# A change to a kernel

A Trainium2 kernel in raw Bass. Each change is traced through the code before it is run; then its result is given, and at the end why.

## The inputs

From the reference program:

~~~python
kernel_name = 'mk_decoder_preln_d4_seqx_r8_1f1ff6'
~~~

The reference program's inputs, by name, type and shape:

~~~text
x: float32 [8, 256, 128]
ctx_1024: float32 [8, 512, 128]
mask_BxSxS2_ik1: int32 [8, 256, 512]
mask_SxS2_ik0: int32 [256, 512]
L0_attn_wq: float32 [128, 1024]
L0_attn_wk_down: float32 [128, 64]
L0_attn_wv_down: float32 [128, 64]
L0_attn_wk_up: float32 [32, 128]
L0_attn_wv_up: float32 [32, 128]
L0_attn_wo: float32 [1024, 128]
L0_xattn_w_q: float32 [128, 128]
L0_xattn_w_k: float32 [128, 128]
L0_xattn_w_v: float32 [128, 128]
L0_xattn_w_o: float32 [128, 128]
L0_ffn_gate_w: float32 [16, 128]
L0_ffn_w1: float32 [16, 128, 512]
L0_ffn_w2: float32 [16, 512, 128]
L1_attn_Wq: float32 [8, 128, 16]
L1_attn_bq: float32 [8, 16]
L1_attn_Wk: float32 [8, 128, 16]
L1_attn_bk: float32 [8, 16]
L1_attn_Wv: float32 [8, 128, 16]
L1_attn_bv: float32 [8, 16]
L1_attn_Wc2q: float32 [8, 16, 8]
L1_attn_bc2q: float32 [8, 8]
L1_attn_Wo: float32 [128, 128]
L1_attn_bo: float32 [128]
L1_attn_g1: float32 [128]
L1_attn_beta1: float32 [128]
L1_attn_g2: float32 [128]
L1_attn_beta2: float32 [128]
L1_attn_W1: float32 [128, 512]
L1_attn_b1: float32 [512]
L1_attn_Wm: float32 [512, 8]
L1_attn_bm: float32 [8]
L1_attn_Wqo: float32 [8, 512]
L1_attn_bqo: float32 [512]
L1_attn_W2: float32 [512, 128]
L1_attn_b2: float32 [128]
L1_xattn_Wq: float32 [128, 128]
L1_xattn_bq: float32 [128]
L1_xattn_Wk: float32 [128, 128]
L1_xattn_bk: float32 [128]
L1_xattn_Wv: float32 [128, 128]
L1_xattn_bv: float32 [128]
L1_xattn_Wo: float32 [128, 128]
L1_xattn_bo: float32 [128]
L1_ffn_gate_query: float32 [16, 128]
L1_ffn_log_temp: float32 []
L1_ffn_w1: float32 [16, 128, 512]
L1_ffn_b1: float32 [16, 512]
L1_ffn_w2: float32 [16, 512, 128]
L1_ffn_b2: float32 [16, 128]
L2_attn_Wq: float32 [128, 1024]
L2_attn_Wkv: float32 [128, 512]
L2_attn_Wo: float32 [1024, 128]
L2_attn_bo: float32 [128]
L2_xattn_Wq: float32 [128, 128]
L2_xattn_bq: float32 [128]
L2_xattn_Wk: float32 [128, 128]
L2_xattn_bk: float32 [128]
L2_xattn_Wv: float32 [128, 128]
L2_xattn_bv: float32 [128]
L2_ffn_gate_w: float32 [8, 128]
L2_ffn_expert_gate: float32 [8, 352, 128]
L2_ffn_expert_up: float32 [8, 352, 128]
L2_ffn_expert_down: float32 [8, 128, 352]
L2_ffn_shared_gate: float32 [352, 128]
L2_ffn_shared_up: float32 [352, 128]
L2_ffn_shared_down: float32 [128, 352]
L3_attn_Wa: float32 [3072, 128]
L3_attn_Wout_w: float32 [128, 1024]
L3_attn_Wout_b: float32 [128]
L3_xattn_Wq: float32 [128, 128]
L3_xattn_bq: float32 [128]
L3_xattn_Wk: float32 [128, 128]
L3_xattn_bk: float32 [128]
L3_xattn_Wv: float32 [128, 128]
L3_xattn_bv: float32 [128]
L3_xattn_Wo: float32 [128, 128]
L3_xattn_bo: float32 [128]
L3_ffn_router_w: float32 [32, 128]
L3_ffn_router_b: float32 [32]
L3_ffn_weights1: float32 [32, 128, 32]
L3_ffn_bias1: float32 [32, 32]
L3_ffn_weights2: float32 [32, 32, 128]
L3_ffn_bias2: float32 [32, 128]
~~~

## The kernel

This version passes the check below. Parts that the changes do not touch are left out, as marked.

~~~python
import concourse.bass as bass
from concourse import mybir
from concourse.alu_op_type import AluOpType as ALU
from contextlib import ExitStack
import struct
import numpy as np
F32 = mybir.dt.float32
BF16 = mybir.dt.bfloat16
I32 = mybir.dt.int32
U32 = mybir.dt.uint32
ACT = mybir.ActivationFunctionType
AX = mybir.AxisListType.X
P = 128
B = 8
S = 256
# ... lines 16 to 26 left out
BANK = 512
# ... lines 28 to 33 left out
        self.sem, self.per_pass = sem, per_pass
# ... lines 35 to 63 left out
class Ahead:
    def __init__(self, nc, ctx, name, kept, w):
        self.kept, self.used, self.w, self.tiles, self.loads, self.own = kept, 0, w, {}, [], True
        self.sem = ctx.enter_context(nc.semaphore(name + "_weights_ahead"))
# ... lines 68 to 78 left out
    def load(self, eng):
        for dst, source in self.loads:
            eng.dma_start(dst, source).then_inc(self.sem, 16)
# ... lines 82 to 131 left out
def attention(nc, x_sb, const, w, cfg, ahead):
# ... lines 133 to 156 left out
    with ExitStack() as ctx:
        sb = lambda n, s, d=F32: ctx.enter_context(nc.sbuf_tensor(cfg["name"] + n, s, d))
        ps = lambda n, s, d=F32: ctx.enter_context(nc.psum_tensor(cfg["name"] + n, s, d))
        sem = Semaphores(nc, ctx, cfg["name"])
# ... lines 161 to 255 left out
        stage = [0 if n < early else later.get(it[0], 1) for n, it in enumerate(items)]
        full = [sem.step(f"full_{st}_", max(1, stage.count(st))) for st in range(5)]
        took = {(who, st): sem.step(f"{who}_took_{st}_", max(1, sum(i[2] == who and stage[n] == st for n, i in enumerate(items))))
                for who in ("act", "dve") for st in range(5)}
        def item(kind, which=0):
            return [n for n, i in enumerate(items) if i[0] == kind][which]
# ... lines 262 to 305 left out
        def order_by_parts():
            front = [("ln", 0), ("ln_rest", 0)]
            for n, it in enumerate(items):
# ... lines 309 to 330 left out
            for i, (kind, k) in enumerate(rear):
# ... lines 332 to 335 left out
                both += [(f[0], f[1], 1) for j, f in enumerate(front) if min(j * places // len(front), len(rear) - 1) == i]
            return both
        def order_by_slots():
# ... lines 339 to 347 left out
            first = {a: n for n, (kind, a, who) in enumerate(items) if kind == "s"}
# ... lines 349 to 357 left out
        both = order_by_slots() if small else order_by_parts()
# ... lines 359 to 361 left out
        bank_of, before = {}, {}
        for pos, (n, off) in enumerate(order):
# ... lines 364 to 406 left out
        with nc.Block() as block:
# ... lines 408 to 495 left out
            def _(dve):
                def masks_and_ready():
                    dve.wait_ge(ready, n_ready)
                    ahead.loaded(dve)
                    if masked and not mask_each:
                        dve.wait_ge(mask_loaded, 32)
                        for m, made_of in enumerate((mask_q[:], mask_k[:, 0])):
# ... lines 503 to 505 left out
                def step(kind, k, b, par):
# ... lines 507 to 515 left out
                    if kind == "ln_rest":
# ... lines 517 to 521 left out
                        if mask_each:
                            wait_step(dve, masks_in, b, 16)
                            two_back(dve, t_full, b)
                            for m, dst in enumerate((mask_q[:], mask_k[:, par])):
                                dve.tensor_scalar(dst.rearrange("p a b -> p (a b)"), mask_in[:, m, :], 1.0, MASKED_FINITE,
# ... lines 527 to 726 left out
            def _(pe):
                def step(kind, k, b, par):
# ... lines 729 to 854 left out
                    if kind in ("values", "values_first", "values_second"):
# ... lines 856 to 867 left out
                        for i, (col, t, q0, nq) in enumerate(pieces):
# ... lines 869 to 882 left out
                        if not small:
                            for i, (col, t, q0, nq) in enumerate(pieces):
# ... lines 885 to 915 left out
def attention_rows(nc, x_sb, const, w, cfg, ahead, follow):
    C, kd = cfg["chunks"], cfg["kd"]
    R = P // kd
# ... lines 919 to 926 left out
    P_RING, T_RING, SUM_RING = 2 * R, 3 * R, 4
# ... lines 928 to 962 left out
    number = {o: n for n, o in enumerate(items)}
# ... lines 964 to 972 left out
    with ExitStack() as ctx:
        sb = lambda n, s, d=F32: ctx.enter_context(nc.sbuf_tensor(name + n, s, d))
        ps = lambda n, s, d=F32: ctx.enter_context(nc.psum_tensor(name + n, s, d))
        sem = Semaphores(nc, ctx, name)
# ... lines 977 to 997 left out
        top = sb("top", [P, SUM_RING, R, QT])
# ... lines 999 to 1021 left out
        rotation_count = {o: n + 1 for n, o in enumerate(rotations)}
# ... lines 1023 to 1030 left out
        def projected(eng, o):
# ... lines 1032 to 1034 left out
            if kind == "q":
                dst = qT[:, par, k * 2:k * 2 + 2, :].rearrange("p c s -> p (c s)")
            elif kind == "k":
                dst = kT[:, par, k * 2:k * 2 + 2, :].rearrange("p c s -> p (c s)")
            elif vcols >= BANK:
                t, c0 = divmod(k * BANK, vcols)
                dst = v[:, par, t, c0:c0 + BANK]
            else:
                dst = v[:, par].rearrange("p t c -> p (t c)")
            return dst, bank[:, 0:dst.shape[1]], took[consumer[kind]]
# ... lines 1045 to 1049 left out
        with nc.Block() as block:
# ... lines 1051 to 1059 left out
            def _(pool):
                if out_bias:
                    ahead.loaded(pool)
                for o in order:
# ... lines 1064 to 1080 left out
                    if rope and kind in ("q", "k"):
                        r = rotation_count[o] - 1
                        pool.wait_ge(swap_done, r + 1)
                        dst = (qT if kind == "q" else kT)[:, b % 2, 2 * k:2 * k + 2, :]
                        pool.tensor_tensor(dst.rearrange("p c s -> p (c s)"), tilted[:, r % 2, 0, :], swapped[:, r % 2, :],
                                           ALU.add).then_inc(rotated, 1)
            @block.vector
            def _(dve):
                if rope:
                    ahead.loaded(dve)
                for o in order:
# ... lines 1092 to 1124 left out
                    elif kind in ("q", "k", "v") and consumer[kind] == "dve":
                        dst, src, took_it = projected(dve, o)
                        dve.tensor_copy(dst, src).then_inc(took_it, 1)
                    if kind == "max":
                        for n, c, j, slot in heads_of(b, k):
                            bank = ps_s[:, n % s_banks, :]
                            dve.wait_ge(s_full, n + 1)
                            if causal:
                                for t in range(QT):
                                    span = bank[:, S * t:S * t + keys_of(t)]
                                    last = dve.tensor_tensor_reduce(span, span, const["causal_min"][:, S - keys_of(t):S], 1.0, -2 * MASKED,
                                                                    ALU.add, ALU.min, accum_out=top[:, slot, j, t:t + 1])
                                last.then_inc(top_done, 1)
                            else:
                                dve.tensor_reduce(top[:, slot, j, :], bank.rearrange("p (t k) -> p t k", t=QT), AX,
# ... lines 1140 to 1161 left out
            def _(act):
                for o in order:
# ... lines 1164 to 1171 left out
                    if kind in ("q", "k", "v") and consumer[kind] == "act":
                        dst, src, took_it = projected(act, o)
                        act.activation(dst, src, ACT.Copy, scale=cfg["q_scale"] if kind == "q" else 1.0).then_inc(took_it, 1)
                    if kind == "exp":
                        for n, c, j, slot in heads_of(b, k):
# ... lines 1177 to 1179 left out
                            for t in range(QT):
                                last = act.activation(probs[:, n % P_RING, t, 0:keys_of(t)], ps_s[:, n % s_banks, S * t:S * t + keys_of(t)],
                                                      ACT.Exp, scale=-1.0, bias=top[:, slot, j, t:t + 1],
# ... lines 1183 to 1197 left out
            def _(pe):
                ahead.loaded(pe)
                for o in order:
# ... lines 1201 to 1269 left out
                    if kind == "values":
# ... lines 1271 to 1276 left out
                        for i, (col, kt, q0, nq) in enumerate(pieces):
# ... lines 1278 to 1291 left out
def attention_masked(nc, x_sb, const, w, name, ahead):
# ... lines 1293 to 1314 left out
    number = {o: n for n, o in enumerate(items)}
# ... lines 1316 to 1319 left out
    with ExitStack() as ctx:
        sb = lambda n, s, d=F32: ctx.enter_context(nc.sbuf_tensor(name + n, s, d))
        ps = lambda n, s, d=F32: ctx.enter_context(nc.psum_tensor(name + n, s, d))
        sem = Semaphores(nc, ctx, name)
# ... lines 1324 to 1332 left out
        top, sums, inverse = sb("top", [P, 2, QT]), sb("sums", [P, 2, QT]), sb("inverse", [P, 2, QT])
# ... lines 1334 to 1353 left out
        with nc.Block() as block:
# ... lines 1355 to 1379 left out
            def _(dve):
                for o in order:
# ... lines 1382 to 1408 left out
                    if kind == "max":
# ... lines 1410 to 1415 left out
                        dve.tensor_reduce(top[:, par, k:k + 1], bank, AX, ALU.min).then_inc(top_done, 1)
# ... lines 1417 to 1425 left out
            def _(act):
                for o in order:
# ... lines 1428 to 1444 left out
                    if kind == "exp":
# ... lines 1446 to 1448 left out
                        act.activation(probs[:, u % 3, :], ps_s[:, u % 4, :], ACT.Exp, scale=-1.0, bias=top[:, par, k:k + 1],
# ... lines 1450 to 1511 left out
def normalize_all(nc, x_sb, xn, xT, const, name, to_dram=(), stored=None, loads=()):
    with ExitStack() as ctx:
        sb = lambda n, s, d=F32: ctx.enter_context(nc.sbuf_tensor(name + n, s, d))
        sem = Semaphores(nc, ctx, name)
# ... lines 1516 to 1522 left out
        with nc.Block() as block:
# ... lines 1524 to 1552 left out
            def _(sp):
                for dst, s, landed in loads:
                    sp.dma_start(dst, s).then_inc(landed, 16)
                for what, dst in to_dram:
# ... lines 1557 to 1559 left out
                    sp.dma_start(dst.rearrange("(t p) d -> p t d", p=P), s[:]).then_inc(stored, 16)
        sem.clear()
def ffn_argmax_experts(nc, x_sb, const, w, cfg):
# ... lines 1563 to 1570 left out
    with ExitStack() as ctx:
        sb = lambda n, s, d=F32: ctx.enter_context(nc.sbuf_tensor(cfg["name"] + n, s, d))
        sem = Semaphores(nc, ctx, cfg["name"])
# ... lines 1574 to 1605 left out
        with nc.Block() as block:
            @block.sync
            def _(sp):
                sp.dma_start(w_r[:], w["w_r"]).then_inc(router_in, 16)
                sp.dma_start(b_r[:], w["b_r"].broadcast_to([P, E])).then_inc(router_in, 16)
                for dst, s in loads:
                    sp.dma_start(dst, s).then_inc(loaded, 16)
# ... lines 1613 to 1626 left out
            def _(dve):
                n_stat = 0
                for n in range(NT // LN_PART):
# ... lines 1630 to 1632 left out
                    for i, t in enumerate(part):
# ... lines 1634 to 1774 left out
def ffn_routed_experts(nc, x_sb, const, w, cfg, follow):
# ... lines 1776 to 1787 left out
    with ExitStack() as ctx:
        sb = lambda n, s, d=F32: ctx.enter_context(nc.sbuf_tensor(cfg["name"] + n, s, d))
        sem = Semaphores(nc, ctx, cfg["name"])
# ... lines 1791 to 1802 left out
        top = sb("top", [P, 4, NT])
# ... lines 1804 to 1843 left out
        with nc.Block() as block:
# ... lines 1845 to 1901 left out
            def _(dve):
                n_stat = 0
                for n in range(NT // LN_PART):
# ... lines 1905 to 1907 left out
                    for i, t in enumerate(part):
# ... lines 1909 to 1931 left out
                chain(dve.tensor_reduce(top[:, 0], lg, AX, ALU.max))
                chain(dve.tensor_tensor(logits[:], lg, spread(top[:, 0]), ALU.subtract))
                dve.wait_ge(exped, 1)
                chain(dve.tensor_reduce(top[:, 1], prob[:], AX, ALU.add))
                chain(dve.reciprocal(top[:, 1], top[:, 1]))
                chain(dve.tensor_tensor(prob[:], prob[:], spread(top[:, 1]), ALU.mult))
                for k in range(TOP):
                    chain(dve.tensor_reduce(top[:, 2 + k], prob[:], AX, ALU.max))
                    chain(dve.tensor_tensor(hot[:, k], prob[:], spread(top[:, 2 + k]), ALU.is_equal))
                    chain(dve.tensor_tensor(hot[:, k], hot[:, k], down, ALU.mult))
                    chain(dve.tensor_reduce(top[:, 0], hot[:, k], AX, ALU.max))
                    chain(dve.tensor_tensor(hot[:, k], hot[:, k], spread(top[:, 0]), ALU.is_equal))
# ... lines 1944 to 1978 left out
                chain(dve.tensor_tensor(top[:, 0], top[:, 2], top[:, 3], ALU.add))
                chain(dve.tensor_scalar(top[:, 0], top[:, 0], 1e-20, None, ALU.add))
                chain(dve.reciprocal(top[:, 0], top[:, 0]))
                for k in range(TOP):
                    chain(dve.tensor_tensor(top[:, 2 + k], top[:, 2 + k], top[:, 0], ALU.mult))
                def products(n):
                    for i, (c0, rows) in enumerate(parts):
# ... lines 1986 to 2019 left out
                for n in range(NT // PART):
                    dve.wait_ge(gathered[n], 16 * TOP)
                    for k in range(TOP):
                        if k >= 1:
                            dve.wait_ge(x_done, PART * (TOP * n + k))
                        for t in range(n * PART, (n + 1) * PART):
                            dve.scalar_tensor_tensor(x_sb[:, t, :], back[:, k, t, :], top[:, 2 + k, t:t + 1], x_sb[:, t, :], ALU.mult,
                                                     ALU.add).then_inc(x_done, 1)
            @block.scalar
            def _(act):
# ... lines 2030 to 2037 left out
                def gates(n):
                    for i, (c0, rows) in enumerate(parts):
# ... lines 2040 to 2057 left out
            def _(pe):
# ... lines 2059 to 2084 left out
                def hidden(n):
# ... lines 2086 to 2093 left out
                    for i, (c0, rows) in enumerate(parts):
# ... lines 2095 to 2100 left out
                def down(n):
# ... lines 2102 to 2105 left out
                    for a in range(2):
                        for i, (c0, rows) in enumerate(parts):
# ... lines 2108 to 2134 left out
def ffn_capacity_experts(nc, x_sb, const, w, cfg, follow):
    E, HID = 16, 512
    CAP = int(1.25 * NT * P / E)
# ... lines 2138 to 2142 left out
    with ExitStack() as ctx:
        sb = lambda n, s, d=F32: ctx.enter_context(nc.sbuf_tensor(cfg["name"] + n, s, d))
        sem = Semaphores(nc, ctx, cfg["name"])
# ... lines 2146 to 2187 left out
        with nc.Block() as block:
# ... lines 2189 to 2228 left out
            def _(dve):
# ... lines 2230 to 2239 left out
                for n in range(NT // LN_PART):
# ... lines 2241 to 2243 left out
                    for i, t in enumerate(part):
# ... lines 2245 to 2356 left out
                        keep_clock(pe, const, ps[:, 2, :], 100)
                    pe.wait_ge(slots_in[e // PART], 16)
                    if e >= 2:
                        pe.wait_ge(rows_out, e - 1)
                    for a in range(2):
                        last = pe.transpose(t_bank(e)[:, a * HALF:(a + 1) * HALF], slots[:, 2 * e + a, 0:P], const["ident"][0:HALF, 0:HALF])
                    last.then_inc(rows_turned, 1)
                def hidden(e):
                    pe.wait_ge(w_in[e // PART], 32 * PART)
                    pe.wait_ge(rows_out, e + 1)
                    for k in range(2):
                        if e >= 2:
                            pe.wait_ge(h_out, 2 * (e - 2) + k + 1)
                        for c in (2 * k, 2 * k + 1):
                            last = pe.matmul(h_bank(e, k)[:, (c % 2) * CAP:(c % 2 + 1) * CAP], w_1[:, e, c * P:(c + 1) * P],
                                             slotsT[:, e % 2, :], start=True, stop=True)
                        last.then_inc(h_full, 1)
                def back_to_model(e):
                    pe.wait_ge(h_out, 2 * e + 2)
                    if e >= 2:
                        pe.wait_ge(y_out, e - 1)
                    for a in range(2):
                        for c in range(HC):
                            last = pe.matmul(y_bank(e)[:, a * P:(a + 1) * P], hT[:, e % 2, c, a * HALF:(a + 1) * HALF], w_2[:, e, c, :],
                                             start=(c == 0), stop=(c == HC - 1))
                    last.then_inc(y_full, 1)
                turn(0)
                turn(1)
                hidden(0)
                for e in range(E):
                    if e + 2 < E:
                        turn(e + 2)
                    if e + 1 < E:
                        hidden(e + 1)
                    back_to_model(e)
        sem.clear()
def ffn_choosing_experts(nc, x_sb, const, w, cfg, follow):
    E, HID, CAP, ROUNDS = 16, 512, int(S * 2.0 / 16), 6
    W_RING, Y_RING, PART = 4, 4, 4
    HC = HID // P
    BQ = P // CAP
    J = B // BQ
    ROWS = J * P
    with ExitStack() as ctx:
        sb = lambda n, s, d=F32: ctx.enter_context(nc.sbuf_tensor(cfg["name"] + n, s, d))
        sem = Semaphores(nc, ctx, cfg["name"])
        xn = sb("xn", [P, NT, P])
        xT = sb("xT", [P, NT * P])
        xn_dram = nc.dram_tensor(cfg["name"] + "xn_dram", (NT * P, P), F32, kind="Internal").ap()
        sum_dram = [nc.dram_tensor(cfg["name"] + n, (NT * P, P), F32, kind="Internal").ap() for n in ("sum_even", "sum_odd")]
        w_r = sb("w_r", [P, E])
        temp = sb("temp", [P, 3])
        loaded, temp_in, stored = sem("loaded"), sem("temp_in"), sem("stored")
        normalize_all(nc, x_sb, xn, xT, const, cfg["name"] + "ln_", [("x", sum_dram[0]), ("xn", xn_dram)], stored,
                      [(w_r[:], w["w_r"], loaded), (temp[:, 0:1], w["log_temp"].broadcast_to([P, 1]), temp_in)])
        w_1 = sb("w_1", [P, W_RING, HID])
        w_2 = sb("w_2", [P, W_RING, HC, P])
        b_1 = sb("b_1", [P, E, HC])
        b_2 = sb("b_2", [1, E, P])
        blank = sb("blank", [P, NT, P])
        odd_sum = sb("odd_sum", [P, NT, P])
        by_token = sb("by_token", [P, QT * B, E])
        lowered = sb("lowered", [P, QT * B, E])
        exps = sb("exps", [P, QT * B, E])
        tok_small = sb("tok_small", [P, 3, QT * B])
        by_pair = sb("by_pair", [P, S])
        pair_exps = sb("pair_exps", [P, S])
        pair_small = sb("pair_small", [P, 4])
        aff = sb("aff", [P, 2, S])
        gates = sb("gates", [P, CAP])
        picks = sb("picks", [P, CAP], U32)
        picks_f = sb("picks_f", [P, 2, CAP])
        gate_col = sb("gate_col", [P, J, E])
        pick_col = sb("pick_col", [P, J, E], U32)
        rows = sb("rows", [P, E * J, P])
        rowsT = sb("rowsT", [P, 2, ROWS])
        hT = sb("hT", [P, 2, HC, ROWS])
        y = sb("y", [P, Y_RING, J, P])
        ps = ctx.enter_context(nc.psum_tensor(cfg["name"] + "ps", [P, 8, BANK], F32))
        start, logit_full = sem("start"), sem("logit_full")
# ... lines 2437 to 2443 stand in the diff
        w_in = [sem(f"w_in_{n}_") for n in range(W_RING)]
        biases, blanked, zeroed = sem("biases"), sem("blanked"), sem("zeroed")
        h_full, h_out, y_full, y_out = sem("h_full"), sem("h_out"), sem("y_full"), sem("y_out")
        even_back, odd_back, summed = sem("even_back"), sem("odd_back"), sem("summed")
        t_bank = lambda e: ps[:, 1 + e % 2, 0:ROWS]
        h_bank = lambda e, c: ps[:, 4 + 2 * (e % 2) + c // 2, (c % 2) * ROWS:(c % 2 + 1) * ROWS]
        y_bank = lambda e: ps[:, 3 * (e % 2), :]
        with nc.Block() as block:
            @block.sync
            def _(sp):
                sem.start(sp)
                sp.dma_start(b_1[:], w["b_1"].rearrange("e p c -> p e c")).then_inc(biases, 16)
                sp.dma_start(b_2[:], w["b_2"].rearrange("(a e) d -> a e d", a=1)).then_inc(biases, 16)
                for e in range(E):
                    if e >= W_RING:
                        sp.wait_ge(y_full, e - W_RING + 1)
                    sp.dma_start(w_1[:, e % W_RING, :], w["w_1"][e]).then_inc(w_in[e % W_RING], 16)
                    sp.dma_start(w_2[:, e % W_RING], w["w_2"][e]).then_inc(w_in[e % W_RING], 16)
                    if e == W_RING - 1:
                        sp.wait_ge(blanked, 1)
                        sp.dma_start(sum_dram[1].rearrange("(t p) d -> p t d", p=P), blank[:]).then_inc(zeroed, 16)
                        if follow is not None:
                            follow.load(sp)
                sp.wait_ge(scattered[0], 16 * J * (E // 2))
                sp.dma_start(x_sb[:], sum_dram[0].rearrange("(t p) d -> p t d", p=P)).then_inc(even_back, 16)
                sp.wait_ge(scattered[1], 16 * J * (E // 2))
                sp.dma_start(odd_sum[:], sum_dram[1].rearrange("(t p) d -> p t d", p=P)).then_inc(odd_back, 16)
# ... lines 2471 to 2477 stand in the diff
                        pool.indirect_dma_start(rows[:, e * J + j, :], None, xn_dram,
                                                bass.IndirectOffsetOnAxis(ap=pick_col[:, j, e:e + 1], axis=0)).then_inc(
                                                    gathered[e // PART], 16)
                pool.wait_ge(zeroed, 16)
                for e in range(E):
                    if e >= 2:
                        pool.wait_ge(scattered[e % 2], 16 * J * (e // 2))
                    pool.wait_ge(y_out, e + 1)
                    for j in range(J):
                        pool.indirect_dma_start(sum_dram[e % 2], bass.IndirectOffsetOnAxis(ap=pick_col[:, j, e:e + 1], axis=0),
                                                y[:, e % Y_RING, j, :], None, compute_op=ALU.add).then_inc(scattered[e % 2], 16)
            @block.vector
            def _(dve):
                def spread(a):
                    return a.rearrange("p (t a) -> p t a", a=1).broadcast_to([P, QT * B, E])
                dve.wait_ge(start, 1)
                dve.reciprocal(temp[:, 2:3], temp[:, 1:2]).then_inc(start, 1)
                dve.wait_ge(start, 2)
                dve.wait_ge(logit_full, 1)
                for q in range(QT):
                    dve.tensor_scalar(by_token[:, q * B:(q + 1) * B, :],
                                      ps[:, 0, 0:NT * E].rearrange("p (b q e) -> p q b e", b=B, q=QT)[:, q], temp[:, 2:3],
                                      None, ALU.mult).then_inc(start, 1)
                dve.wait_ge(start, 2 + QT)
                dve.tensor_reduce(tok_small[:, 0], by_token[:], AX, ALU.max).then_inc(tok_low, 1)
                dve.wait_ge(tok_low, 1)
                dve.tensor_tensor(lowered[:], by_token[:], spread(tok_small[:, 0]), ALU.subtract).then_inc(tok_low, 1)
                dve.wait_ge(tok_exp, 1)
                dve.tensor_reduce(tok_small[:, 1], exps[:], AX, ALU.add).then_inc(tok_sum, 1)
                dve.wait_ge(tok_log, 1)
                dve.tensor_tensor(by_token[:], lowered[:], spread(tok_small[:, 2]), ALU.subtract).then_inc(tok_new, 1)
                dve.wait_ge(to_pair, 1)
                dve.tensor_reduce(pair_small[:, 0:1], ps[:, 1, 0:S], AX, ALU.max).then_inc(pair_low, 1)
                dve.wait_ge(pair_low, 1)
                dve.tensor_scalar(pair_small[:, 1:2], pair_small[:, 0:1], -1.0, None, ALU.mult).then_inc(pair_low, 1)
                dve.wait_ge(pair_exp, 1)
                dve.reciprocal(pair_small[:, 3:4], pair_small[:, 2:3]).then_inc(pair_sum, 1)
                dve.wait_ge(pair_sum, 1)
                dve.tensor_scalar(by_pair[:], pair_exps[:], pair_small[:, 3:4], None, ALU.mult).then_inc(pair_new, 1)
                for r in range(1, ROUNDS):
                    token_now = ps[:, 2, 0:S].rearrange("p (t e) -> p t e", e=E)
                    dve.wait_ge(to_token, r)
                    dve.tensor_reduce(tok_small[:, 1], token_now, AX, ALU.add).then_inc(tok_sum, 1)
                    dve.wait_ge(tok_sum, 2 * r)
                    dve.reciprocal(tok_small[:, 2], tok_small[:, 1]).then_inc(tok_sum, 1)
                    dve.wait_ge(tok_sum, 2 * r + 1)
                    dve.tensor_tensor(by_token[:], token_now, spread(tok_small[:, 2]), ALU.mult).then_inc(tok_new, 1)
                    dve.wait_ge(to_pair, r + 1)
                    dve.tensor_reduce(pair_small[:, 2:3], ps[:, 1, 0:S], AX, ALU.add).then_inc(pair_sum, 1)
                    dve.wait_ge(pair_sum, 2 * r)
                    dve.reciprocal(pair_small[:, 3:4], pair_small[:, 2:3]).then_inc(pair_sum, 1)
                    dve.wait_ge(pair_sum, 2 * r + 1)
                    dve.tensor_scalar(by_pair[:] if r + 1 < ROUNDS else aff[:, 0, :], ps[:, 1, 0:S], pair_small[:, 3:4], None,
                                      ALU.mult).then_inc(pair_new, 1)
                dve.wait_ge(pair_new, ROUNDS)
                n = 0
                for k in range(CAP // 8):
                    a, eight = aff[:, k % 2, :], slice(8 * k, 8 * k + 8)
                    dve.max(gates[:, eight], a).then_inc(top, 1)
                    n += 1
                    dve.wait_ge(top, n)
                    dve.max_index(picks[:, eight], gates[:, eight], a).then_inc(top, 1)
                    dve.match_replace(aff[:, 1 - k % 2, :], gates[:, eight], a, -1.0).then_inc(top, 1)
                    n += 2
                    dve.wait_ge(top, n)
                dve.tensor_copy(picks_f[:, 0, :], picks[:]).then_inc(top, 1)
# ... lines 2544 to 2555 stand in the diff
                        dve.wait_ge(scattered[e % 2], 16 * J * ((e - Y_RING) // 2 + 1))
                    for j in range(J):
                        last = dve.tensor_scalar(y[:, e % Y_RING, j, :], y_bank(e)[:, j * P:(j + 1) * P], gate_col[:, j, e:e + 1],
                                                 None, ALU.mult)
                    last.then_inc(y_out, 1)
                dve.wait_ge(even_back, 16)
                dve.wait_ge(odd_back, 16)
                dve.tensor_tensor(x_sb[:], x_sb[:], odd_sum[:], ALU.add).then_inc(summed, 1)
            @block.scalar
            def _(act):
                act.wait_ge(temp_in, 16)
                act.activation(temp[:, 1:2], temp[:, 0:1], ACT.Exp).then_inc(start, 1)
                act.wait_ge(tok_low, 2)
                act.activation(exps[:], lowered[:], ACT.Exp).then_inc(tok_exp, 1)
                act.wait_ge(tok_sum, 1)
                act.activation(tok_small[:, 2], tok_small[:, 1], ACT.Ln).then_inc(tok_log, 1)
                act.wait_ge(pair_low, 2)
                act.activation(pair_exps[:], ps[:, 1, 0:S], ACT.Exp, bias=pair_small[:, 1:2],
                               accum_out=pair_small[:, 2:3]).then_inc(pair_exp, 1)
                act.wait_ge(biases, 32)
                def turned_copy(e):
                    act.wait_ge(rows_turned, e + 1)
                    if e >= 2:
                        act.wait_ge(h_full, 2 * (e - 1))
                    act.activation(rowsT[:, e % 2, :], t_bank(e), ACT.Copy).then_inc(rows_out, 1)
                turned_copy(0)
                for e in range(E):
                    if e + 1 < E:
                        turned_copy(e + 1)
                    if e >= 2:
                        act.wait_ge(y_full, e - 1)
                    for k in range(2):
                        act.wait_ge(h_full, 2 * e + k + 1)
                        for c in (2 * k, 2 * k + 1):
                            last = act.activation(hT[:, e % 2, c, :], h_bank(e, c), ACT.Gelu_apprx_tanh, bias=b_1[:, e, c:c + 1])
                        last.then_inc(h_out, 1)
            @block.tensor
            def _(pe):
                pe.wait_ge(loaded, 16)
                for t in range(NT):
                    last = pe.matmul(ps[:, 0, t * E:(t + 1) * E], xT[:, t * P:(t + 1) * P], w_r[:], start=True, stop=True)
                last.then_inc(logit_full, 1)
                for r in range(ROUNDS):
                    pe.wait_ge(tok_new, r + 1)
                    for q in range(QT):
                        last = pe.transpose(ps[:, 1, q * P:(q + 1) * P],
                                            by_token[:, q * B:(q + 1) * B, :].rearrange("p b e -> p (b e)"), const["ident"][:])
                    last.then_inc(to_pair, 1)
                    if r + 1 < ROUNDS:
                        pe.wait_ge(pair_new, r + 1)
                        for q in range(QT):
                            last = pe.transpose(ps[:, 2, q * P:(q + 1) * P], by_pair[:, q * P:(q + 1) * P], const["ident"][:])
                        last.then_inc(to_token, 1)
                pe.wait_ge(top, 3 * (CAP // 8) + 2)
                pe.transpose(ps[0:CAP, 3, 0:P], picks_f[:, 1, :], const["ident"][:])
                pe.transpose(ps[0:CAP, 3, P:2 * P], gates[:], const["ident"][:]).then_inc(picked, 1)
                pe.wait_ge(biases, 32)
                def turn(e):
                    if e == 0:
                        keep_clock(pe, const, ps[:, 1, :], 50)
                    pe.wait_ge(gathered[e // PART], 16 * J * PART)
                    if e >= 2:
                        pe.wait_ge(rows_out, e - 1)
                    for j in range(J):
                        last = pe.transpose(t_bank(e)[:, j * P:(j + 1) * P], rows[:, e * J + j, :], const["ident"][:])
                    last.then_inc(rows_turned, 1)
                def hidden(e):
                    pe.wait_ge(w_in[e % W_RING], 32 * (e // W_RING + 1))
                    pe.wait_ge(rows_out, e + 1)
                    for k in range(2):
                        if e >= 2:
                            pe.wait_ge(h_out, 2 * (e - 2) + k + 1)
                        for c in (2 * k, 2 * k + 1):
                            last = pe.matmul(h_bank(e, c), w_1[:, e % W_RING, c * P:(c + 1) * P], rowsT[:, e % 2, :], start=True, stop=True)
                        last.then_inc(h_full, 1)
                def back(e):
                    pe.wait_ge(h_out, 2 * e + 2)
                    if e >= 2:
                        pe.wait_ge(y_out, e - 1)
                    for j in range(J):
                        out = y_bank(e)[:, j * P:(j + 1) * P]
                        for c in range(HC):
                            pe.matmul(out, hT[:, e % 2, c, j * P:(j + 1) * P], w_2[:, e % W_RING, c, :], start=(c == 0), stop=False)
                        last = pe.matmul(out, const["ones"][0:1, :], b_2[:, e, :], start=False, stop=True)
                    last.then_inc(y_full, 1)
                turn(0)
                turn(1)
                hidden(0)
                for e in range(E):
                    if e + 2 < E:
                        turn(e + 2)
                    if e + 1 < E:
                        hidden(e + 1)
                    back(e)
        sem.clear()
def attention_fidelity(nc, x_sb, y_all, const, w, name, tail_loads, tail_loaded, ahead, follow):
    H, HD, NQ = 8, 16, 8
    PAIRS, GROUPS, RING3 = H // 2, 2, 3
    HALF, TILT, SIN_PART, EPS_COS = 0.5, 0.1, 10.0, 1e-8
    SMALL = HALF * TILT
    EDGE = SMALL * (1.0 - 2.0 ** -20)
    QK_SCALE = -HALF * HD ** -0.5
    LN_STEPS = 3 * QT + 1
    G = B * GROUPS
    P_RING, T_RING = 4, 8
    COPIES = ("act", "dve")
    copy_engine = lambda n: COPIES[n % len(COPIES)]
    order = []
    def put(kind, b, k=0):
        if 0 <= b < B:
            order.append((kind, b, k))
    for b in range(-3, B):
        put("cw", b, 0)
        for h in range(H):
            put("sin", b, h)
        put("norms", b + 1)
        put("cw", b, 1)
        put("x", b + 2)
        put("weigh", b, 0)
        put("exp", b, 0)
        put("q", b + 2)
        put("weigh", b, 1)
        put("turn", b, 0)
        put("cw", b, 2)
        put("exp", b, 1)
        put("rows", b + 1)
        put("k", b + 2)
        put("weigh", b, 2)
        put("turn", b, 1)
        put("cw", b, 3)
        put("qc", b + 1)
        put("inverse", b, 0)
        put("exp", b, 2)
        put("c", b + 2)
        put("weigh", b, 3)
        put("turn", b, 2)
        put("dots", b + 1, 0)
        put("values", b, 0)
        put("spread", b, 0)
# ... lines 2695 to 2714 left out
    number = {o: n for n, o in enumerate(items)}
# ... lines 2716 to 2720 left out
    wide_number = {o: n for n, o in enumerate(wides)}
# ... lines 2722 to 2725 left out
    with ExitStack() as ctx:
        sb = lambda n, s, d=F32: ctx.enter_context(nc.sbuf_tensor(name + n, s, d))
        ps = lambda n, s, d=F32: ctx.enter_context(nc.psum_tensor(name + n, s, d))
        sem = Semaphores(nc, ctx, name)
# ... lines 2730 to 2749 left out
        top, sums = sb("top", [P, 2, H, QT]), sb("sums", [P, 2, H, QT])
# ... lines 2751 to 2790 left out
        with nc.Block() as block:
            @block.sync
            def _(sp):
                if ahead.own:
                    ahead.load(sp)
                for dst, s in tail_loads:
                    sp.dma_start(dst, s).then_inc(tail_loaded, 16)
# ... lines 2798 to 2867 left out
            def _(dve):
# ... lines 2869 to 2871 left out
                for o in order:
# ... lines 2873 to 2934 left out
                    if kind == "weigh":
# ... lines 2936 to 2942 left out
                        for a in range(2):
# ... lines 2944 to 2946 left out
                            for t in range(QT):
                                part = work[:, par, h, t * S:(t + 1) * S]
                                last = dve.tensor_tensor_reduce(part, bank[:, t * S:(t + 1) * S], part, 1.0, -2 * MASKED, ALU.add, ALU.min,
                                                                accum_out=top[:, par, h, t:t + 1])
# ... lines 2951 to 2976 left out
            def _(act):
                act.wait_ge(scaled, 2)
                for o in order:
# ... lines 2980 to 2984 left out
                    if kind in ("q", "k"):
# ... lines 2986 to 2988 left out
                        dst, bias, factor = (qT, b_qs, QK_SCALE) if kind == "q" else (kT, b_k, 1.0)
                        for c in range(GROUPS):
                            last = act.activation(dst[:, b % RING3, c, :], ps_m[:, c * S:(c + 1) * S], ACT.Identity, scale=factor,
# ... lines 2992 to 3007 left out
                    if kind == "exp":
                        for h in (2 * k, 2 * k + 1):
# ... lines 3010 to 3013 left out
                            for t in range(QT):
                                last = act.activation(probs[:, n % P_RING, t, :], work[:, par, h, t * S:(t + 1) * S], ACT.Exp, scale=-1.0,
                                                      bias=top[:, par, h, t:t + 1], accum_out=sums[:, par, h, t:t + 1])
# ... lines 3017 to 3031 left out
            def _(pe):
# ... lines 3033 to 3035 left out
                for o in order:
# ... lines 3037 to 3072 left out
                    if kind == "c":
# ... lines 3074 to 3077 left out
                        for a, (src, wts) in enumerate(((qT, w_cs), (kT, w_c))):
# ... lines 3079 to 3087 left out
                    if kind == "qc":
                        pe.wait_ge(hat_done, b + 1)
                        banks = wide_banks(o)
                        for a, src in enumerate((q_hat[:, par], c_tok[:, par, 1])):
# ... lines 3092 to 3152 left out
    sem = Semaphores(nc, ctx, name)
# ... lines 3154 to 3160 left out
def fidelity_tail(nc, x_sb, y_all, const, t, name):
# ... lines 3162 to 3165 left out
    with ExitStack() as ctx:
        sb = lambda n, s: ctx.enter_context(nc.sbuf_tensor(name + n, s, F32))
        ps = lambda n, s: ctx.enter_context(nc.psum_tensor(name + n, s, F32))
        sem = t["semaphores"]
# ... lines 3170 to 3188 left out
        with nc.Block() as block:
# ... lines 3190 to 3196 left out
                pool.wait_ge(t["sem"], LOADED)
# ... lines 3198 to 3213 left out
            def _(dve):
# ... lines 3215 to 3225 left out
                def normalize(dst, src, which, i):
                    dve.wait_ge(powered, which * NB + i + 1)
                    for a in range(i * TB, (i + 1) * TB):
                        dve.tensor_scalar(dst[:, a, :], src[:, a, :], mean_var[:, which, a, 0:1], rstd[:, which, a:a + 1],
# ... lines 3230 to 3277 left out
                act.wait_ge(t["sem"], LOADED)
# ... lines 3279 to 3294 left out
                pe.wait_ge(t["sem"], LOADED)
# ... lines 3296 to 3342 left out
        sem = Semaphores(nc, own, "start_")
# ... lines 3344 to 3360 left out
def decoder(nc, x, out, const_in, layers):
    experts = {"L0f": ffn_capacity_experts, "L1f": ffn_choosing_experts, "L2f": ffn_routed_experts, "L3f": ffn_argmax_experts}
    with ExitStack() as ctx:
# ... lines 3364 to 3367 left out
        for n, name in enumerate(ORDER):
# ... lines 3369 to 3456 left out
def layouts(I):
# ... lines 3458 to 3495 left out
    for i,(c0,n) in enumerate([(0,128),(128,128),(256,96)]): wd[:n,:,i]=dt[:,c0:c0+n].transpose(1,0,2)
# ... lines 3497 to 3563 left out
~~~

## The check

Each version is built for the chip and then run in the instruction-level simulator with its race detector on. The run must end, and the outputs must be finite and agree with the reference within bounds. A version can fail by a data race, a semaphore race, a deadlock, NaN or inf, wrong values, a read of memory that it has not written, or a refusal by the build. The simulator fills memory that was never written with NaN and refuses most reads of bytes that still belong to an earlier tile.

## Change 1, to the kernel above

~~~diff
--- before.py
+++ after.py
@@ -2437,7 +2437,7 @@
         tok_low, tok_exp, tok_sum, tok_log, tok_new = (sem(n) for n in ("tok_low", "tok_exp", "tok_sum", "tok_log", "tok_new"))
         pair_low, pair_exp, pair_sum, pair_new = (sem(n) for n in ("pair_low", "pair_exp", "pair_sum", "pair_new"))
         to_pair, to_token = sem("to_pair"), sem("to_token")
-        top, picked, cols = sem("top"), sem("picked"), sem("cols")
+        top, picked, cols, gate_cols = sem("top"), sem("picked"), sem("cols"), sem("gate_cols")
         rows_turned, rows_out = sem("rows_turned"), sem("rows_out")
         gathered = [cfg["pool_dma"](f"L1f_gathered_{n}") for n in range(E // PART)]
         scattered = [cfg["pool_dma"]("L1f_scattered_even"), cfg["pool_dma"]("L1f_scattered_odd")]
@@ -2471,7 +2471,7 @@
             @block.gpsimd
             def _(pool):
                 pool.memset(blank[:], 0.0).then_inc(blanked, 1)
-                pool.wait_ge(cols, 4 * 2)
+                pool.wait_ge(cols, BQ)
                 pool.wait_ge(stored, 32)
                 for e in range(E):
                     for j in range(J):
@@ -2544,12 +2544,12 @@
                 dve.wait_ge(top, n + 1)
                 dve.tensor_scalar(picks_f[:, 1, :], picks_f[:, 0, :], const["first_token"][:, 0:1], None, ALU.add).then_inc(top, 1)
                 dve.wait_ge(picked, 1)
-                for i, dst in enumerate((pick_col, gate_col)):
+                for i, (dst, copied_out) in enumerate(((pick_col, cols), (gate_col, gate_cols))):
                     for q in range(BQ):
                         dve.tensor_copy(dst[CAP * q:CAP * (q + 1)],
                                         ps[0:CAP, 3, i * P:(i + 1) * P].rearrange("c (j q e) -> c q j e", j=J, q=BQ)[:, q]).then_inc(
-                                            cols, 1)
-                dve.wait_ge(cols, 2 * BQ)
+                                            copied_out, 1)
+                dve.wait_ge(gate_cols, BQ)
                 for e in range(E):
                     dve.wait_ge(y_full, e + 1)
                     if e >= Y_RING:
~~~

### Trace

1. The hunks in order.
 - Hunk 1 adds semaphore `gate_cols` beside `top, picked, cols`.
 - Hunk 2 lowers the Pool wait from `cols >= 8` to `cols >= BQ`. It guards the gathers that use `pick_col` as offsets.
 - Hunk 3 makes the four `pick_col` copies increment `cols` and the four `gate_col` copies increment `gate_cols`. DVE now waits `gate_cols >= BQ` instead of `cols >= 2 * BQ`. Source of all eight copies: PSUM bank 3, partitions 0:32, columns 0:128 for picks and 128:256 for gates.

2. Constants: E=16, CAP=int(256*2/16)=32, BQ=128/32=4, J=8/4=2, ROWS=256, PART=4. The old constant `4 * 2` equals 2*BQ=8, so it covered all eight copies.

3. Is `pick_col` complete when Pool passes `cols >= 4`? Only the i=0 copies increment `cols`, one each for q=0..3, so 4 means all four quadrants of `pick_col` have landed. Pool's gathers and later scatters read `pick_col` only and never touch `gate_col`. Complete by count.

4. Is `gate_col` complete for its reader? DVE reads `gate_col[:, j, e:e + 1]` as a scalar in the y step, behind `dve.wait_ge(gate_cols, BQ)`. Four increments come from the i=1 copies, so the value is reached and no other instruction increments it. No deadlock and no ambiguous wait arises; DVE needs only its own queue to reach 4.

5. What else did the old Pool wait order? Bank 3 is read by all eight copies, and its earlier writers are the two transposes behind `picked`. Its next writer: `y_bank = lambda e: ps[:, 3 * (e % 2), :]`, so e=0 uses bank 0 and e=1 uses bank 3. `t_bank` uses banks 1 and 2, `h_bank` banks 4 to 7. So `back(1)` overwrites bank 3, columns 0:256, on all 128 partitions, with `start=(c == 0)`. This overlaps the bytes ps[0:32, 3, 128:256] that the gate copies read.

6. Question: is `back(1)` ordered after the gate copies? Its own waits: `pe.wait_ge(h_out, 2 * e + 2)`, that is 4; the `y_out` wait is under `if e >= 2`, so it is absent at e=1. Follow the chain on PE before it.
 - `turn(0)`, `turn(1)`: `gathered[0] >= 16*2*4 = 128`, incremented by Pool gathers, behind `cols >= 4`, `stored >= 32`.
 - `hidden(0)`, `hidden(1)`, `hidden(2)`: `w_in`, `rows_out`, `h_out`, the last two from Act.
 - `turn(2)`, `turn(3)`: `rows_out >= 1` and 2, from Act.
 - `back(0)`: `h_out >= 2`.
 
7. The Act side: `turned_copy(e)` waits `rows_turned` and `h_full`, both from PE; the Gelu steps wait `h_full`, and `y_full` from e=2. SP waits for weights on `y_full`, and on `blanked` from Pool. None of these is incremented by DVE. The last DVE increment that reaches PE through Pool is `cols` at 4, from the fourth pick copy, which stands before the gate copies in the DVE queue.

8. Could `y_out` close it? DVE does y step 0 after `gate_cols >= 4`, and `y_out >= 1` would imply the gate copies finished. But PE first waits on `y_out` in `back(2)`, one trip after the write to bank 3. Pool waits on `y_out` only after all gathers have been issued. That leaves `back(1)` unordered.

9. Before the change the path was closed: Pool waited for all eight copies, then gathers, `gathered`, transposes, and so on to `back(1)`. Now the gate copies can in principle be pending when PE writes. In practice gathers take microseconds, but elapsed time is not an ordering. The Trainium skill's PSUM page requires semaphore guarding by bank and quadrant; a PE write and a VectorE read of one bank and quadrant collide, and even equal bytes are involved here.

10. Remaining places. The first `back(0)` target, bank 0, was read by DVE for logits long before, ahead of the `cols` increments, so it is ordered. `keep_clock` on bank 1 likewise follows the pair reductions. `gate_cols` is made through `sem(...)`, like its neighbours; the class body is left out, so the semaphore total cannot be formed. Tensor operands of the copies are unchanged.

11. Weighing: counts and values hold, and no hang appears. The missing order between the four `gate_col` copies reading PSUM bank 3 and the `back(1)` matmuls writing it is present on every schedule as an absent edge, which a race detector should report. The forecast is a data race on bank 3.

Verdict before the run: it fails with a data race (chance of passing: 7 in 100).

### Result

The version failed with a data race.

~~~text
PsumBankConflict: PSUM bank conflict (core 0): PE WRITE(L1f_ps) and the earlier DVE READ(L1f_ps) both use PSUM bank 3, partitions 0-31, and nothing orders them: the earlier instruction is DVE instruction #2394 and engine PE is only synchronized with DVE instructions through #2390.
Prior Instruction I-16685 : DVE TensorCopy out=[dt.float32@L1f_gate_col_set+3072:[[32, 32], [1, 32]]] in=[dt.float32@L1f_ps_set+1712:[[4096, 32], [64, 2], [1, 16]]]  update:S[L1f_gate_cols]++1
Current Instruction I-17069 :  PE Matmult wait:S[L1f_h_out]>=4 out=[dt.float32@L1f_ps_set+1536:[[4096, 128], [1, 128]]] in=[dt.float32@L1f_w_2_set+512:[[2048, 128], [1, 128]], dt.float32@L1f_hT_set+1024:[[2048, 128], [1, 128]]] start_tensor_calc=True stop_tensor_calc=False tile_size=(128, 128) tile_position=(0, 0) 
~~~

## Trying a fix

Steps 6 to 9 found this fault. DVE #2394 is the fourth `gate_col` copy (q=3), reading from offset 1712 = 1536 + 128 + 48; PE knows DVE only through #2390, the fourth `pick_col` copy. The `h_out>=4` matmul is `back(1)`; it needs `gate_cols` at `BQ`.

~~~diff
--- before.py
+++ after.py
@@ -2633,4 +2633,6 @@
                     if e >= 2:
                         pe.wait_ge(y_out, e - 1)
+                    if e == 1:
+                        pe.wait_ge(gate_cols, BQ)
                     for j in range(J):
                         out = y_bank(e)[:, j * P:(j + 1) * P]
~~~

The new wait precedes the first write of `y_bank` to bank 3, and four increments mean that all gate copies have read it. Those copies wait only for `picked`, which PE signals earlier, so no cycle arises. Later odd steps follow `back(1)` in queue order. Pool still starts after the pick copies. The remaining risk is a second lost order or how the left-out class treats a semaphore with two waiting engines, as `cols` formerly had; both look small. Chance of passing: 94 in 100.

The patched version passed the check.

The pass confirms that four `gate_cols` increments are reached and that `back(1)` is now ordered after the `gate_col` copies; the patched version was not run on a chip. The patch cures the fault and leaves Pool's wait at `BQ`, as the change set it. It gives up only a possible overlap of those copies with `back(1)`; `back(0)` and the turn and hidden steps before it stay free of the wait. A wait for `y_out` at 1 in `back(1)` would also give the order, but would hold PE until the first `y` step too.

## Why change 1 failed

The deciding rule is in the message and in the Trainium skill's PSUM page: two engines on one bank and quadrant need an order. Before the change Pool's wait for `cols` at 8 supplied it, carried to PE by `gathered`.

On a chip an overlap raises `PSUM_COLLISION`, with wrong data for the reader. The reported matmul (j = 0) writes columns 0:128 only, so that pair shares the bank and quadrant but no bytes; the j = 1 matmuls of `back(1)` write columns 128:256, the bytes that the gate copies read. The gathers and matmuls in between make an overlap unlikely in time, but nothing in the failing version forbids it; not run.

The trace in hindsight. The forecast was right. Steps 5 to 8 decided it, and they hold.

The pass of the patched version settles the doubt in step 10 over the semaphore total: `gate_cols` fits. No second fault was named.

To carry over. When a wait's count is lowered to the increments whose output the waiter reads, list also the other reads and writes that the dropped increments stood for. For each, find the next access that conflicts with it, which in PSUM includes any use of the same bank and quadrant by another engine, and the wait that now orders the two.
